# A change to a kernel

A Trainium2 kernel in raw Bass. Each change is traced through the code before it is run; then its result is given, and at the end why.

## The inputs

From the reference program:

~~~python
kernel_name = 'mk_flamingo_gated_d2_seqx_r8_370c61'
~~~

The reference program's inputs, by name, type and shape:

~~~text
x: float32 [64, 64, 128]
ctx_1024: float32 [64, 64, 128]
g_xattn: float32 [2]
g_ffn: float32 [2]
L0_xattn_wq_w: float32 [128, 128]
L0_xattn_wq_b: float32 [128]
L0_xattn_wk_w: float32 [128, 128]
L0_xattn_wk_b: float32 [128]
L0_xattn_wv_w: float32 [128, 128]
L0_xattn_wv_b: float32 [128]
L0_xattn_wo_w: float32 [128, 128]
L0_xattn_wo_b: float32 [128]
L0_ffn_Wg: float32 [128, 8]
L0_ffn_W1: float32 [8, 128, 256]
L0_ffn_W2: float32 [8, 128, 256]
L0_ffn_W3: float32 [8, 256, 128]
L1_xattn_w_sim: float32 [384]
L1_xattn_b_sim: float32 [1]
L1_xattn_W_qv: float32 [512, 128]
L1_xattn_b_qv: float32 [128]
L1_ffn_Wg: float32 [8, 128]
L1_ffn_bg: float32 [8]
L1_ffn_W1: float32 [8, 64, 128]
L1_ffn_W2: float32 [8, 128, 64]
~~~

## The kernel

This version passes the check below. Parts that the changes do not touch are left out, as marked.

~~~python
from contextlib import ExitStack
import numpy as np
import concourse.bass as bass
from concourse import mybir
F32 = mybir.dt.float32
BF16 = mybir.dt.bfloat16
F32R = mybir.dt.float32r
U32 = mybir.dt.uint32
ACT = mybir.ActivationFunctionType
ALU = mybir.AluOpType
AX = mybir.AxisListType.X
P = 128
D = 128
# ... lines 14 to 18 left out
E = 8
HID = 256
R = 64
SCALING = 2.0
# ... lines 23 to 37 stand in the diff
CH = TOKENS // P
UA = CH // 2
UH = UA // HALVES
UT = UH + 3
U4 = CH // 4
UG = U4 // HALVES
S_BANK, OWN_BANK = (7, 3), (3, 7)
LG_FIRST = 2
# ... lines 46 to 55 stand in the diff
def constants():
    c = np.zeros((P, C_N), np.float32)
    p = np.arange(P)
    c[:, C_ID:C_ID + P] = np.eye(P)
    c[p, C_KM + (p % 32) // DH] = 1
    c[p, C_VM + p // L] = 1
# ... lines 62 to 72 stand in the diff
    for h in range(2):
        a = ahead - h * half
        c[:, C_BD + h * NB:C_BD + (h + 1) * NB] = np.where((a >= 0) & (a < half), float(E) ** a, 0)
    far = np.zeros((2, P + 4 * P), np.float32)
    far[0, :L] = FAR
    far[1, L:P] = FAR
    k = np.arange(4 * P) % P
# ... lines 80 to 82 left out
def flamingo(nc, x, ctx_tok, ctx_t, wq, wk, wv, wo, cols, rows, gates, consts, far,
             f0_wg, f0_w12, f0_w3, wqv, f1_wg, f1_w1, f1_w2, out):
    with ExitStack() as stack:
        def sb(name, shape, dt=F32):
            return stack.enter_context(nc.sbuf_tensor(name, shape, dt))
# ... lines 88 to 91 left out
        cst = sb("cst", [P, C_N])
# ... lines 93 to 135 left out
        yb = sb("yb", [P, 4, D])
        zero = sb("zero", [P, D])
# ... lines 138 to 141 left out
        run = sb("run", [P, E])
        pos = sb("pos", [P, 2, E])
        ohp = sb("ohp", [P, 2, 2, E])
        rowu = sb("rowu", [P, 2, 4], U32)
        kept_row = sb("kept_row", [P, UA, 4])
        kept_e = sb("kept_e", [P, UA, 4])
        kept_w = sb("kept_w", [P, UA, 4])
        kept_dif = sb("kept_dif", [P, UA, 2])
        kept_pe2 = sb("kept_pe2", [P, UA, 2])
# ... lines 151 to 169 stand in the diff
        lg = sb("lg", [P, 4, E])
        top = sb("top", [P, 4, 8])
        idx = sb("idx", [P, 4, 8], U32)
# ... lines 173 to 206 left out
        f1w1_l = sb("f1w1_l", [P, E * R], F32R)
        xTh = sb("xTh", [P, 2, 4 * P], F32R)
# ... lines 209 to 214 stand in the diff
        def hqc(u):
            return (hqT[:], PT[:, 0, :])[u % 2]
        def ehqc(u):
            return (ehq[:], PT[:, 1, :])[u % 2]
# ... lines 219 to 226 stand in the diff
        ld_cT = [sem(f"ld_cT{i}") for i in range(2)]
        ld_cC = sem("ld_cC")
        sent_s = [sem(f"sent{i}") for i in range(2)]
        zeroed = sem("zeroed")
        ld_b = [sem(f"ld_b{i}") for i in range(4)]
        st_b = [sem(f"st_b{i}") for i in range(4)]
        back_s = [sem(f"back{i}") for i in range(3)]
# ... lines 234 to 236 left out
        def S(name):
            if name not in names:
                names[name] = sem(name)
            return names[name]
# ... lines 241 to 278 left out
        def blocks(eng, step, first, last):
# ... lines 280 to 283 left out
        def _(sp):
            sp.dma_start(xs[:, 0:4, :], x_v[:, 0:4, :]).then_inc(ld_x[0], 16)
            sp.dma_start(cst[:], consts).then_inc(ld_small, 16)
            sp.dma_start(colv[:], cols).then_inc(ld_small, 16)
            sp.dma_start(rowv[:], rows.partition_broadcast(P)).then_inc(ld_small, 16)
            sp.dma_start(gate[:], gates.partition_broadcast(P)).then_inc(ld_small, 16)
            sp.dma_start(farf[:], far).then_inc(ld_small, 16)
            for s in range(2):
                sp.dma_start(cT[:, s, 0:2 * P], ctx_t[:, 2 * P * s:2 * P * (s + 1)]).then_inc(ld_cT[s], 16)
            for i in range(1, 4):
                some = slice(X_FIRST[i], X_FIRST[i + 1])
                sp.dma_start(xs[:, some, :], x_v[:, some, :]).then_inc(ld_x[i], 16)
            sp.dma_start(f0w12_s[:], f0_w12).then_inc(ld_f0, 16)
            sp.dma_start(f0w3_s[:], f0_w3).then_inc(ld_f0, 16)
            sp.dma_start(wqv_s[:], wqv).then_inc(ld_c, 16)
            sp.dma_start(f1g_s[:], f1_wg).then_inc(ld_f1, 16)
# ... lines 300 to 312 stand in the diff
                sp.wait_ge(S("a_s"), NG * UA)
                sp.dma_start(QK[:, u, :].rearrange("p (c d) -> p c d", d=D), ctx_v[:, 4 * u:4 * u + 4, :]).then_inc(ld_cC, 16)
            def c_columns(u):
                sp.wait_ge(S("a_pt"), NG * UA)
                sp.dma_start(ctxT[:, u, :], ctx_t[:, 4 * P * u:4 * P * (u + 1)]).then_inc(ld_cC, 16)
            for u in range(UA - 2):
                sp.wait_ge(S("a_v"), u + 1)
# ... lines 320 to 345 stand in the diff
            sp.wait_ge(S("stored"), 16 * U4)
        @block.gpsimd
        def _(pool):
            start_at_one(pool, "gpsimd")
            for c, value in enumerate((EPS, 1.0, -0.5, float(np.e))):
# ... lines 351 to 353 left out
            nc.gpsimd.memset(zero[:], 0.0).then_inc(fill, 1)
            nc.gpsimd.memset(onb[:], 1.0).then_inc(fill, 1)
            nc.gpsimd.memset(chosen[:], 0.0).then_inc(fill, 1)
            nc.gpsimd.memset(QK[:, 0:U4 // 2, :], 0.0).then_inc(fill, 1)
            pool.dma_start(f0g_s[:], f0_wg).then_inc(ld_f0g, 16)
            pool.wait_ge(fill, 10)
            def rstd(k, u, n):
                pool.wait_ge(S(f"mv{k}"), 1 + u * n + n)
                h = k % 2
                nc.gpsimd.tensor_tensor(ve[:, h, 0:n], mv[:, h, 0:n, 1], half[:, 0:1].to_broadcast([P, n]), ALU.add).then_inc(S(f"ve{k // 3}"), 1)
                pool.wait_ge(S(f"ve{k // 3}"), stats_units[k] + u + 1)
                nc.gpsimd.tensor_copy(ln[:, bass.ds(u * n, n), 0], mv[:, h, 0:n, 0])
                nc.gpsimd.tensor_tensor(ln[:, bass.ds(u * n, n), 1], ve[:, h, 0:n], half[:, 2:3].to_broadcast([P, n]), ALU.pow).then_inc(S(f"ln{k}"), 1)
            def second_weight(u):
                pool.wait_ge(S("dif"), UA + u + 1)
                nc.gpsimd.tensor_tensor(pe2[:], half[:, 3:4].to_broadcast([P, 4]), dif[:], ALU.pow).then_inc(S("second"), 1)
# ... lines 370 to 374 left out
            def send(u, s, behind=None):
                wait_alone(pool, S("r_row"), u + 1)
                rows = xr_end if isinstance(u, int) and u == UA - 1 else xr[:, s]
                for k in range(2):
                    for c in range(2):
                        if behind:
                            pool.wait_ge(S("b_xt"), behind[2 * k + c])
                        nc.gpsimd.indirect_dma_start(sent, bass.IndirectOffsetOnAxis(ap=rowu[:, s, 2 * k + c:2 * k + c + 1], axis=0),
                                                     rows[:, c, :], None).then_inc(sent_s[s], 16)
            def fetch(u, columns, *behind):
                s = u % 3
                if columns[0] == 0:
                    if u >= 3:
                        pool.wait_ge(S("c_sum"), u * 2 - 3)
                    nc.gpsimd.tensor_copy(gidx[:, s, :].rearrange("p (a j) -> p a j", a=2), back[:, bass.ds(u * 2, 2), :]).then_inc(S("c_idx"), 1)
# ... lines 390 to 399 stand in the diff
            rstd(1, 0, 2)
            def w12_low(e):
                pool.wait_ge(S("w12_h"), e + 1)
                nc.gpsimd.tensor_tensor(f0w12_l[:, bass.ds(e, 1), :], f0w12_s[:, bass.ds(e, 1), :], f0w12_h[:, bass.ds(e, 1), :],
                                        ALU.subtract).then_inc(S("w12_l"), 1)
            def body_a(u, s, left):
# ... lines 406 to 445 stand in the diff
                pool.wait_ge(S("d_xhs"), u + 1)
                nc.gpsimd.tensor_tensor(xTl[:, u % 2, :], xT[:, u % 2, :], xTh[:, u % 2, :], ALU.subtract).then_inc(S("d_xls"), 1)
            fetch(4, range(4), ("c_s", 2), ("c_mt", 2), ("c_pt", 2), ("c_hc", 2))
            rstd(2, 3, 4)
            fetch(4, range(4, 6), ("c_s", 3), ("c_mt", 3))
            rstd(3, 0, 4)
            fetch(4, range(6, 8), ("c_pt", 3), ("c_hc", 3))
            fetch(5, range(2), ("c_s", 4), ("c_mt", 4))
# ... lines 454 to 488 left out
        def _(a):
# ... lines 490 to 548 left out
            def b_step(t, q, first, last):
                k = q % 2
                if last >= 0:
                    a.wait_ge(S("b_xt"), t + 1)
# ... lines 553 to 558 left out
                if first >= 2 and last >= -2:
                    a.wait_ge(S("b_at"), t - 1)
                    if first >= 4:
                        a.wait_ge(S("b_y"), t - 3)
# ... lines 563 to 570 stand in the diff
                nc.scalar.activation(xc(u), bank[5][:], ACT.Copy).then_inc(S("c_xts"), 1)
# ... lines 572 to 618 left out
            for t in range(NB + 3):
# ... lines 620 to 627 left out
                    r_xts(UA - 1)
# ... lines 629 to 635 stand in the diff
                    c_e3(1)
                if t == NB + 1:
                    c_exp(0, 0)
                if t == NB + 2:
                    c_nrm(0, 0)
                    c_bexp(0)
            b_store(NB - 1)
# ... lines 643 to 682 left out
        def _(v):
# ... lines 684 to 690 left out
            def moments(k, u, n):
                wait_alone(v, S(f"ln{k}"), 1 + u)
                wait_alone(v, S(f"bn{k // 3}"), CH * (k % 3) + u * n + n)
                for c in range(n):
                    nc.vector.bn_aggr(mv[:, k % 2, c, :], stat[:, k % 2, c, :]).then_inc(S(f"mv{k}"), 1)
# ... lines 696 to 726 left out
            nc.vector.tensor_copy(run[:], cst[:, C_RG:C_RG + E]).then_inc(S("r_run"), 1)
# ... lines 728 to 803 left out
            def r_experts(w):
                v.wait_ge(S("idx"), w * 2 + 2)
                nc.vector.tensor_copy(kept_experts(w), idx[:, 0:2, 0:2].rearrange("p c k -> p k c")).then_inc(S("r_kept"), 1)
            def r_hot(w):
                v.wait_ge(S("r_kept"), w + 1)
                nc.vector.tensor_tensor(oh[:, :, 0:2, :], iota.unsqueeze(1).unsqueeze(1).to_broadcast([P, 2, 2, E]),
                                        kept_experts(w).unsqueeze(3).to_broadcast([P, 2, 2, E]), ALU.is_equal).then_inc(S("oh"), 1)
            def denominator(u):
                v.wait_ge(S("second"), u + 1)
                nc.vector.tensor_scalar(den[:], pe2[:], 1.0, None, ALU.add).then_inc(S("den"), 1)
# ... lines 814 to 816 left out
            def first_weight(u):
                v.wait_ge(S("den"), u * 2 + 2)
                nc.vector.tensor_scalar(w1g[:], den[:], tg[:, 3:4], SCALING, ALU.mult, ALU.mult).then_inc(S("w"), 1)
            def second_weight(u):
                v.wait_ge(S("w"), u * 2 + 1)
                nc.vector.tensor_tensor(w2g[:], w1g[:], pe2[:], ALU.mult).then_inc(S("w"), 1)
            def r_ln(w, s):
                if not isinstance(w, int) or 2 <= w < UA - 1:
                    v.wait_ge(sent_s[s], (w - s) * 32)
                norm(w, 2, xr_end if isinstance(w, int) and w == UA - 1 else xr[:, s], "r_ln", 1)
            def r_mask(w):
                v.wait_ge(S("oh"), w + 1)
                nc.vector.tensor_tensor(chosen[:], oh[:, 0, 0:2, :], oh[:, 1, 0:2, :], ALU.add).then_inc(S("r_m"), 1)
# ... lines 830 to 837 stand in the diff
                v.wait_ge(S("r_pos"), w + 1)
                nc.vector.tensor_tensor(ohp[:], oh[:, :, 0:2, :], pos[:].unsqueeze(1).to_broadcast([P, 2, 2, E]), ALU.mult).then_inc(S("r_ohp"), 1)
                nc.vector.tensor_tensor(run[:], bank[3][:, RK + 2 * E:RK + 3 * E], run[:], ALU.add).then_inc(S("r_run"), 1)
            def r_sum(w):
                v.wait_ge(S("r_ohp"), w + 1)
                nc.vector.tensor_reduce(kept_row[:, bass.ds(w, 1), :].rearrange("p a j -> p (a j)"),
                                        ohp[:].rearrange("p k c e -> p (k c) e"), AX, ALU.add).then_inc(S("r_red"), 1)
            def r_keep(w, s):
                v.wait_ge(S("r_red"), w + 1)
                nc.vector.tensor_copy(rowu[:, s, :], kept_row[:, bass.ds(w, 1), :].rearrange("p a j -> p (a j)")).then_inc(S("r_row"), 1)
            n_table = [0]
            def then(ins):
                n_table[0] += 1
# ... lines 851 to 907 stand in the diff
                nc.vector.tensor_tensor(table[:, 0, words(h)], table[:, 0, words(h)], table[:, 2, words(h)], ALU.bitwise_or).then_inc(S("table"), 1)
# ... lines 909 to 926 stand in the diff
            def kept_inverses():
                v.wait_ge(S("kept_w"), UA // KEPT + 1)
                nc.vector.reciprocal(kept_den[:], kept_den[:]).then_inc(S("kept_w"), 1)
            def kept_first():
                v.wait_ge(S("kept_w"), UA // KEPT + 2)
                nc.vector.tensor_scalar(kept_w[:, :, 0:2], kept_den[:], tg[:, 2:3], None, ALU.mult).then_inc(S("kept_w"), 1)
            def kept_other():
                v.wait_ge(S("kept_w"), UA // KEPT + 3)
# ... lines 935 to 941 stand in the diff
                    r_pos(u - 3)
# ... lines 943 to 945 left out
                if has(u + 3):
                    wait(v, S("a_xt"), u + 2)
                    if isinstance(u, int):
# ... lines 949 to 952 left out
                if isinstance(u, int) and -2 <= u < 2:
# ... lines 954 to 958 left out
                    a_vs(u, s)
# ... lines 960 to 978 stand in the diff
                    t_before()
# ... lines 980 to 986 stand in the diff
                    logits(1, u - 2, 2, bank[3][:, 2 * P:2 * P + 2 * E].rearrange("p (c e) -> p c e", e=E))
# ... lines 988 to 1008 left out
            def b_step(t, q, first, last):
                k = q % 2
                if last >= 0:
                    v.wait_ge(S("b_xts"), t + 1)
                    nc.vector.tensor_tensor(xbl[:, k, :], bank[4][:, 0:P], xbh[:, k, :], ALU.subtract).then_inc(S("b_xls"), 1)
# ... lines 1014 to 1024 left out
            def comb(u, k, a):
# ... lines 1026 to 1032 left out
                for c in range(2):
                    xk = xs[:, u * 4 + (2 * a + c), :]
                    last = nc.vector.scalar_tensor_tensor(xk, yg[:, s, 4 * a + 2 * k + c, :],
# ... lines 1036 to 1100 left out
            for t in range(NB + 3):
# ... lines 1102 to 1125 left out
                if t == 10:
                    r_pos(n)
# ... lines 1128 to 1157 stand in the diff
                    nc.vector.tensor_tensor(f1w1_l[:], f1w1_s[:], f1w1_h[:], ALU.subtract).then_inc(prep, 1)
                if t == 36:
# ... lines 1160 to 1165 left out
                    kept_other()
                if t == 27:
# ... lines 1168 to 1195 stand in the diff
            c_br(0)
            c_wrow(0)
# ... lines 1198 to 1203 left out
            def d_gate(u, s, k):
# ... lines 1205 to 1208 left out
                nc.vector.tensor_tensor(hgg[:, k % 2, :].rearrange("p (e r) -> p e r", r=R),
                                        hg[:, k % 2, :].rearrange("p (e r) -> p e r", r=R),
                                        cmb[:, s, k, :].unsqueeze(2).to_broadcast([P, E, R]), ALU.mult).then_inc(S("d_hgg"), 1)
            def d_acc(u, k):
                v.wait_ge(S("d_y"), 1 + u * 4 + (k + 1))
                xk = xs[:, u * 4 + k, :]
                nc.vector.tensor_tensor(xk, bank[(6, 0)[k % 2]][:, 0:D], xk, ALU.add).then_inc(S("d_x"), 1)
            def d_share(u):
                v.wait_ge(S("oh"), UA + u * 2 + 2)
                v.wait_ge(S("w"), u * 2 + 2)
                for h, w in enumerate((w1g, w2g)):
                    nc.vector.tensor_tensor(oh[:, h], oh[:, h], w[:].unsqueeze(2).to_broadcast([P, 4, E]), ALU.mult).then_inc(S("ohw"), 1)
# ... lines 1221 to 1368 left out
        def _(pe):
            start_at_one(pe, "tensor")
            mm = nc.tensor.matmul
# ... lines 1372 to 1436 left out
            def r_x(w, s):
                pe.wait_ge(S("r_ln"), w + 1)
                pe.wait_ge(S("r_run"), w + 1)
                rows = xr_end if isinstance(w, int) and w == UA - 1 else xr[:, s]
                transposes("r_xt", bank[3], lambda c: rows[:, c, :], 2)
            def r_lg(w):
                pe.wait_ge(S("r_xts"), w + 1)
                for c in range(2):
                    last = mm(bank[3][:, 2 * P + E * c:2 * P + E * (c + 1)], xT[:, 1, P * c:P * (c + 1)], f0g_s[:], start=True, stop=True)
                last.then_inc(S("lgp"), 1)
            def r_rank(w):
                pe.wait_ge(S("r_m"), w + 1)
                of = [bank[3][:, RK + E * c:RK + E * (c + 1)] for c in range(3)]
                mm(of[0], upb[:], chosen[:, 0, :], start=True, stop=True)
                mm(of[1], onb[:], chosen[:, 0, :], start=True, stop=False)
                mm(of[1], upb[:], chosen[:, 1, :], start=False, stop=True)
# ... lines 1453 to 1464 stand in the diff
            def it_a(u, s):
# ... lines 1466 to 1468 left out
                if isinstance(u, int) and u == UT + 1:
                    pe.wait_ge(S("table"), 1)
# ... lines 1471 to 1507 left out
            pe.wait_ge(S("table"), 1)
            pe.wait_ge(ld_f0, 32)
            pe.wait_ge(S("w12_l"), E)
            words = {}
            def block_of(turn):
                return max(TURN * turn - 3, 0)
            def load_word(turn):
                if block_of(turn) >= NW:
                    pe.wait_ge(S("table"), 2)
# ... lines 1517 to 1521 left out
            def b_step(t):
                q, first, last = t % TURN, min(t, TURN), NB - 1 - t
                k = q % 2
                if last >= 0:
# ... lines 1526 to 1528 left out
                    transposes("b_xt", bank[4], lambda c: xb[:, q % 4, :], 1)
                if first >= 1 and last >= -1:
                    e = expert(t, 1)
                    pe.wait_ge(S("b_xls"), t)
                    high, low = (w[:, bass.ds(e, 1), :].rearrange("p e n -> p (e n)") for w in (f0w12_h, f0w12_l))
# ... lines 1534 to 1540 stand in the diff
                    if first >= 3:
# ... lines 1542 to 1555 left out
            for t in range(4 * TURN):
# ... lines 1557 to 1569 left out
                if t == 6:
# ... lines 1571 to 1577 stand in the diff
                pe.wait_ge(S("c_ln"), u + 1)
                transposes("c_xt", bank[5], lambda c: xn[:, s, c, :], 4)
            def c_s(u, s):
                pe.wait_ge(ld_cC, 32 * U4)
# ... lines 1582 to 1594 left out
            def c_mt(u):
                pe.wait_ge(S("c_mcol"), u + 1)
                mm(bank[OWN_BANK[u // UG]][:, P:2 * P], mcol[:].rearrange("p c r -> p (c r)"), ident, start=False, stop=True).then_inc(S("c_mt"), 1)
# ... lines 1598 to 1626 left out
            def it_c(u, end):
# ... lines 1628 to 1653 left out
                    d_lg(first, 0)
# ... lines 1655 to 1668 stand in the diff
            c_pt(0, 0)
# ... lines 1670 to 1672 left out
            pe.wait_ge(S("b_ys"), NB)
# ... lines 1674 to 1683 left out
            def d_h(u, s, k):
# ... lines 1685 to 1690 left out
                mm(o, low, f1w1_h[:], start=False, stop=True).then_inc(S("d_h"), 1)
# ... lines 1692 to 1782 left out
~~~

## The check

Each version is built for the chip and then run in the instruction-level simulator with its race detector on. The run must end, and the outputs must be finite and agree with the reference within bounds. A version can fail by a data race, a semaphore race, a deadlock, NaN or inf, wrong values, a read of memory that it has not written, or a refusal by the build. The simulator fills memory that was never written with NaN and refuses most reads of bytes that still belong to an earlier tile.

## Change 1, to the kernel above

~~~diff
--- before.py
+++ after.py
@@ -23,15 +23,18 @@
 TOKENS = 64 * L
 EPS = 1e-5
 HALVES = 2
-REGION = TOKENS // HALVES + P
+REGION = TOKENS + P
 ROWS = E * REGION + E * P
 TURN = 8
 PACK = 10
 RK = 2 * P + 2 * E
 TB = RK + 4 * E
-NBH = 2 * TOKENS // HALVES // P + E
-NB = HALVES * NBH
-NW = NBH - 3
+PAIRS = 2 * TOKENS // P
+NB = PAIRS + E - 1
+NBF = PAIRS // HALVES - (E - 1)
+NBH = PAIRS // HALVES + E
+NW = NBF - PACK + 1
+NS = 3 * E
 WRITTEN = {1: "a_x", 2: "c_sum", 3: "c_x"}
 WRITES = {1: 1, 2: 2, 3: 1}
 FAR = -1e30
@@ -46,10 +49,13 @@
 X_FIRST = (0, 4, 12, 20, CH)
 stats_units = {0: 0, 1: U4, 2: U4 + UA, 3: 0}
 gated = {1: 0, 3: UA}
+TAIL = 16
+CTX = 22
+COMB = 53
 KEPT = UA // 4
 BQ, BK, BV, W1S, W2S, W3S = range(6)
-C_ID, C_KM, C_VM, C_IO, C_BI, C_UP, C_RG, C_TR, C_P, C_RW, C_MK, C_BD = (
-    0, 128, 132, 134, 142, 144, 272, 288, 352, 354, 356, 358)
+C_ID, C_KM, C_VM, C_IO, C_BI, C_UP, C_RG, C_RC, C_TR, C_P, C_RW, C_RE, C_ST, C_BD = (
+    0, 128, 132, 134, 142, 144, 272, 280, 288, 352, 353, 354, 356, 380)
 C_N = C_BD + 2 * NB
 R_BO, R_BQV, R_BG = 0, 128, 256
 R_N = 264
@@ -62,11 +68,12 @@
     c[:, C_IO:C_IO + E] = np.arange(E)
     c[p, C_BI + p // L] = 1
     c[:, C_UP:C_UP + P] = p[:, None] < p[None, :]
-    for h in range(HALVES):
-        c[:, C_RG + h * E:C_RG + (h + 1) * E] = h * ROWS + np.arange(E) * REGION
-        c[:, C_P + h] = p - h * NBH
-        c[:, C_RW + h] = (p - h * NBH) * P + h * ROWS
-    c[:, C_MK] = p < NBH
+    c[:, C_RG:C_RG + E] = np.arange(E) * REGION
+    c[:, C_RC:C_RC + E] = np.arange(E) * REGION - (P - 1)
+    c[:, C_P] = p
+    c[:, C_RW] = p * P
+    c[:, C_RE] = E * REGION
+    c[:, C_ST:C_ST + NS] = np.where(np.arange(NS) % E == E - 1, 1 - E, 1)
     c[:, C_TR:C_TR + E * E] = (np.arange(E)[:, None] >= np.arange(E)[None, :]).reshape(-1)
     ahead = p[:, None] - np.arange(NB)[None, :]
     half = PACK // 2
@@ -151,19 +158,28 @@
         kept_den = sb("kept_den", [P, UA, 2])
         back = sb("back", [P, UA, 4], U32)
         cnt = sb("cnt", [P, E], U32)
-        cntf = sb("cntf", [P, E])
-        nbf = sb("nbf", [P, E])
+        full = sb("full", [P, E])
+        full1 = sb("full1", [P, E])
+        rest = sb("rest", [P, E])
         trn = sb("trn", [P, E, E])
         cs = sb("cs", [P, E])
-        shift = sb("shift", [P, HALVES, E])
+        starts = sb("starts", [P, NS + 1])
+        rows_at = sb("rows_at", [P, NS + 1])
+        steps_at = sb("steps_at", [P, 2, NS])
+        back_by = sb("back_by", [P, 2 * E + 1])
+        back_step = sb("back_step", [P, 2 * E])
+        back_at = sb("back_at", [P, 2 * E])
+        gf = sb("gf", [P, E])
         ge = sb("ge", [P, E])
+        gs = sb("gs", [P, NS])
+        sd = sb("sd", [P, 2, NS])
         ej = sb("ej", [P, 1])
         en = sb("en", [P, HALVES])
         cn = sb("cn", [P, 1])
+        en_cn = sb("en_cn", [P, 2])
         first_row = sb("first_row", [P, HALVES])
         table = sb("table", [1, 3, NB], U32)
-        tail = sb("tail", [1, HALVES, E], U32)
-        eqd = sb("eqd", [P, 4 * UH, E])
+        tail = sb("tail", [1, E], U32)
         bkf = sb("bkf", [P, 4 * UH])
         gidx = sb("gidx", [P, 3, 8], U32)
         yg = sb("yg", [P, 3, 8, D])
@@ -209,6 +225,7 @@
         xTl = sb("xTl", [P, 2, 4 * P], F32R)
         hg = sb("hg", [P, 2, E * R])
         hgg = sb("hgg", [P, 2, E * R])
+        eqd = hgg[:, 0, :].rearrange("p (j c) -> p j c", c=2 * E)
         hT = PT[:, 0:2, :]
         def xc(u):
             return (xT[:, 0, :], xT[:, 1, :], PT[:, 2, :], PT[:, 3, :])[u % UG]
@@ -219,8 +236,8 @@
         ident = cst[:, C_ID:C_ID + P]
         iota = cst[:, C_IO:C_IO + E]
         bank = [stack.enter_context(nc.psum_tensor(f"bank{i}", [P, 512], F32)) for i in range(8)]
-        sent = nc.dram_tensor("sent", (HALVES * ROWS, D), F32, kind="Internal").ap()
-        done = [nc.dram_tensor(f"done{h}", (NBH * P, D), F32, kind="Internal").ap() for h in range(HALVES)]
+        sent = nc.dram_tensor("sent", (ROWS, D), F32, kind="Internal").ap()
+        done = nc.dram_tensor("done", (NB * P, D), F32, kind="Internal").ap()
         ld_x = [sem(f"ld_x{i}") for i in range(4)]
         ld_small, ld_attn, ld_f0g, ld_f0, ld_c, ld_f1 = (
             sem(n) for n in ("ld_small", "ld_attn", "ld_f0g", "ld_f0", "ld_c", "ld_f1"))
@@ -300,13 +317,17 @@
             sp.dma_start(f1w1_s[:], f1_w1).then_inc(ld_f1, 16)
             sp.dma_start(f1w2_s[:], f1_w2).then_inc(ld_f1, 16)
             def half_sent(h):
-                sp.wait_ge(zeroed, 16 * E * HALVES)
-                sp.wait_ge(S("tails"), 16 * E * (h + 1))
+                if h == 1:
+                    sp.wait_ge(zeroed, 16 * E * 2)
                 sp.wait_ge(S("table"), h + 1)
                 for i in range(2):
                     sp.wait_ge(sent_s[i], 32 * UH * (h + 1))
             def first_of(t):
-                return sp.value_load(table[0:1, 1, t:t + 1], min_val=0, max_val=HALVES * ROWS - P)
+                return sp.value_load(table[0:1, 1, t:t + 1], min_val=0, max_val=ROWS - P)
+            def zero_after(e):
+                sp.wait_ge(S("tail"), 1)
+                r = sp.value_load(tail[0:1, e:e + 1], min_val=e * REGION, max_val=e * REGION + TOKENS)
+                sp.dma_start(sent[bass.ds(r, P), :], zero[:]).then_inc(zeroed, 16)
             def b_load(t, r):
                 sp.dma_start(xb[:, t % 4, :], sent[bass.ds(r, P), :]).then_inc(ld_b[t % 4], 16)
             def c_tokens(u):
@@ -320,26 +341,27 @@
                 sp.dma_start(cT[:, u % 2, 0:2 * P], ctx_t[:, 2 * P * (u + 2):2 * P * (u + 3)]).then_inc(ld_cT[u % 2], 16)
                 if u == 1:
                     sp.wait_ge(fill, 10)
-                    for h in range(HALVES):
-                        for e in range(E):
-                            r = h * ROWS + E * REGION + P * e
-                            sp.dma_start(sent[r:r + P, :], zero[:]).then_inc(zeroed, 16)
+                    for e in range(E):
+                        r = E * REGION + P * e
+                        sp.dma_start(sent[r:r + P, :], zero[:]).then_inc(zeroed, 16)
             half_sent(0)
             for t in range(4):
                 b_load(t, first_of(t))
             r = first_of(4)
             for t in range(4, NB):
-                if t == NBH:
+                if t == NBF:
                     half_sent(1)
                     r = first_of(t)
                 sp.wait_ge(S("b_xt"), t - 3)
                 b_load(t, r)
-                if t + 1 < NB and t + 1 != NBH:
+                if t + 1 < NB and t + 1 != NBF:
                     r = first_of(t + 1)
-                if 10 <= t < 10 + 4 * U4 and t % 4 == 2:
-                    c_columns((t - 10) // 4)
-                if 10 <= t < 10 + 4 * U4 and t % 4 == 0:
-                    c_tokens((t - 10) // 4)
+                if TAIL <= t < TAIL + E:
+                    zero_after(t - TAIL)
+                if CTX <= t < CTX + 4 * U4 and t % 4 == 2:
+                    c_columns((t - CTX) // 4)
+                if CTX <= t < CTX + 4 * U4 and t % 4 == 0:
+                    c_tokens((t - CTX) // 4)
             with sp.Fori(0, U4, 1) as u:
                 sp.wait_ge(S("d_x"), 1 + u * 4 + 4)
                 sp.dma_start(out_v[:, bass.ds(u * 4, 4), :], xs[:, bass.ds(u * 4, 4), :]).then_inc(S("stored"), 16)
@@ -390,10 +412,10 @@
                     wait_alone(pool, S("c_idx"), u + 1)
                 for i, j in enumerate(columns):
                     if u < UG:
-                        pool.wait_ge(S("b_xt"), NBH + 5 + 35 * (8 * u + j) // 32)
+                        pool.wait_ge(S("b_xt"), NBH + 5 + 7 * (8 * u + j) // 8)
                     else:
                         pool.wait_ge(S(behind[i][0]), behind[i][1])
-                    nc.gpsimd.indirect_dma_start(yg[:, s, j, :], None, done[u // (U4 // HALVES)],
+                    nc.gpsimd.indirect_dma_start(yg[:, s, j, :], None, done[0:NBH * P, :] if u < UG else done,
                                                  bass.IndirectOffsetOnAxis(ap=gidx[:, s, j:j + 1], axis=0)).then_inc(back_s[s], 16)
             with pool.Fori(0, U4) as u:
                 rstd(0, u, 4)
@@ -406,40 +428,30 @@
                 if left:
                     rstd(1, u + 1, 2)
                 send(u, s)
-            def zero_after(h):
-                pool.wait_ge(S("tail"), h + 1)
-                for e in range(E):
-                    r = pool.value_load(tail[0:1, h, e:e + 1], min_val=h * ROWS + e * REGION,
-                                        max_val=h * ROWS + e * REGION + TOKENS // HALVES)
-                    pool.dma_start(sent[bass.ds(r, P), :], zero[:]).then_inc(S("tails"), 16)
             with pool.Fori(0, E // 2) as i:
                 for s in range(2):
                     body_a(i * 2 + s, s, 2)
                     w12_low(i * 2 + s)
             for u in range(E, UA - 3):
                 body_a(u, u % 2, UA - 1 - u)
-                if u == UH + 1:
-                    zero_after(0)
             rstd(1, UA - 2, 2)
             rstd(1, UA - 1, 2)
             send(UA - 3, 1, (4, 5, 6, 7))
-            send(UA - 2, 0, (9, 11, 13, 15))
-            send(UA - 1, 1, (17, 19, 21, 23))
-            zero_after(1)
+            send(UA - 2, 0, (8, 9, 10, 11))
+            send(UA - 1, 1, (12, 13, 14, 15))
             kept_seconds()
             def returned(h):
                 pool.wait_ge(S("back"), h + 1)
                 for k in range(4):
-                    pool.wait_ge(st_b[k], 16 * (NBH // 4) * (h + 1))
+                    stored = range(k, (NBH, NB)[h], 4)
+                    pool.wait_ge(st_b[k], 16 * len(stored))
             returned(0)
             fetch(0, range(8))
             fetch(1, range(8))
-            fetch(2, range(2))
             rstd(2, 0, 4)
-            fetch(2, range(2, 8))
-            fetch(3, range(1))
+            fetch(2, range(8))
             rstd(2, 1, 4)
-            fetch(3, range(1, 8))
+            fetch(3, range(8))
             rstd(2, 2, 4)
             returned(1)
             def low_part(u):
@@ -563,8 +575,7 @@
                     nc.scalar.activation(aT[:, k], bank[6][:, 0:2 * P].rearrange("p (j n) -> p j n", n=P), ACT.Copy).then_inc(S("b_ats"), 1)
             def b_store(t):
                 a.wait_ge(S("b_ys"), t + 1)
-                r = (t % NBH) * P
-                a.dma_start(done[t // NBH][r:r + P, :], yb[:, t % 4, :]).then_inc(st_b[t % 4], 16)
+                a.dma_start(done[P * t:P * (t + 1), :], yb[:, t % 4, :]).then_inc(st_b[t % 4], 16)
             def c_xts(u):
                 a.wait_ge(S("c_xt"), u + 1)
                 wait(a, S("c_y"), u - 3)
@@ -629,7 +640,7 @@
                 if t == 8:
                     a.wait_ge(ld_f1, 48)
                     nc.scalar.activation(f1w1_h[:], f1w1_s[:], ACT.Copy).then_inc(S("w1_h"), 1)
-                if t == NB - 11:
+                if t == NB - 8:
                     c_e3(0)
                     c_xts(0)
                 if t == NB:
@@ -830,8 +841,6 @@
             def r_pos(w):
                 v.wait_ge(S("r_rank"), w + 1)
                 v.wait_ge(S("r_run"), w + 1)
-                if isinstance(w, int) and w >= UH:
-                    v.wait_ge(S("r_new"), 1)
                 nc.vector.tensor_tensor(pos[:], bank[3][:, RK:RK + 2 * E].rearrange("p (c e) -> p c e", e=E),
                                         run[:].unsqueeze(1).to_broadcast([P, 2, E]), ALU.add).then_inc(S("r_pos"), 1)
             def r_own(w):
@@ -851,57 +860,105 @@
                 ins.then_inc(S("steps"), 1)
             def stepped():
                 v.wait_ge(S("steps"), n_table[0])
-            def t_count(h):
-                v.wait_ge(S("r_run"), UH * (h + 1) + 1)
-                nc.vector.tensor_copy(tail[:, h, :], run[0:1, :]).then_inc(S("tail"), 1)
-                then(nc.vector.tensor_tensor(cntf[:], run[:], cst[:, C_RG + h * E:C_RG + (h + 1) * E], ALU.subtract))
-                stepped()
-                if h == 0:
-                    v.wait_ge(S("tail"), 1)
-                    nc.vector.tensor_copy(run[:], cst[:, C_RG + E:C_RG + 2 * E]).then_inc(S("r_new"), 1)
-                then(nc.vector.tensor_scalar(cnt[:], cntf[:], float(P - 1), None, ALU.add))
-            def t_blocks():
-                stepped()
+            def t_full():
+                v.wait_ge(S("r_run"), UH + 1)
+                then(nc.vector.tensor_tensor(cnt[:], run[:], cst[:, C_RG:C_RG + E], ALU.subtract))
+                stepped()
+            def t_full_blocks():
                 then(nc.vector.tensor_scalar(cnt[:], cnt[:], 7, None, ALU.logical_shift_right))
                 stepped()
-                then(nc.vector.tensor_copy(nbf[:], cnt[:]))
-            def t_ends():
-                stepped()
-                then(nc.vector.tensor_tensor(trn[:], nbf[:].unsqueeze(1).to_broadcast([P, E, E]),
+                then(nc.vector.tensor_copy(full[:], cnt[:]))
+            def summed(blocks):
+                stepped()
+                then(nc.vector.tensor_tensor(trn[:], blocks[:].unsqueeze(1).to_broadcast([P, E, E]),
                                              cst[:, C_TR:C_TR + E * E].rearrange("p (e f) -> p e f", f=E), ALU.mult))
+            def t_full_ends():
+                summed(full)
+                stepped()
+                then(nc.vector.tensor_reduce(starts[:, 1:E + 1], trn[:], AX, ALU.add))
+            def t_owner():
+                stepped()
+                then(nc.vector.tensor_tensor(ge[:], cst[:, C_P:C_P + 1].to_broadcast([P, E]), starts[:, 1:E + 1], ALU.is_ge))
+                stepped()
+                then(nc.vector.tensor_reduce(ej[:], ge[:], AX, ALU.add))
+            def t_expert():
+                then(nc.vector.tensor_tensor(gf[:], ge[:], full[:], ALU.mult))
+                stepped()
+                then(nc.vector.tensor_scalar(en[:, 0:1], ej[:], float(E - 1), None, ALU.min))
+            def t_before():
+                then(nc.vector.tensor_reduce(cn[:], gf[:], AX, ALU.add))
+                stepped()
+            def t_first():
+                then(nc.vector.scalar_tensor_tensor(cn[:], cn[:], -float(P), cst[:, C_RW:C_RW + 1], ALU.mult, ALU.add))
+                stepped()
+                nc.vector.scalar_tensor_tensor(first_row[:, 0:1], ej[:], float(REGION), cn[:], ALU.mult, ALU.add).then_inc(S("t_col"), 1)
+            def t_runs():
+                nc.vector.memset(starts[:, 0:1], 0.0)
+                nc.vector.memset(back_by[:, 0:1], 0.0)
+                then(nc.vector.tensor_scalar(starts[:, E + 1:2 * E + 1], iota, starts[:, E:E + 1], 1.0, ALU.add, ALU.add))
+                nc.vector.tensor_copy(rows_at[:, 0:E], cst[:, C_RG:C_RG + E])
+                nc.vector.tensor_copy(rows_at[:, NS:NS + 1], cst[:, C_RE:C_RE + 1])
+                then(nc.vector.scalar_tensor_tensor(rows_at[:, E:2 * E], full[:], float(P), cst[:, C_RG:C_RG + E], ALU.mult, ALU.add))
+            def t_run_rows():
+                stepped()
+                then(nc.vector.tensor_scalar(rows_at[:, 2 * E:NS], rows_at[:, E:2 * E], float(P), None, ALU.add))
+                nc.vector.tensor_copy(steps_at[:, 0, :], cst[:, C_ST:C_ST + NS])
+                then(nc.vector.tensor_scalar(full1[:], full[:], 1.0, None, ALU.add))
+            def back_first(h):
+                stepped()
+                then(nc.vector.scalar_tensor_tensor(back_by[:, 1:2 * E + 1].rearrange("p (e c) -> p c e", c=2),
+                                                    starts[:, E * h:E * (h + 2)].rearrange("p (c e) -> p c e", e=E), -float(P),
+                                                    rows_at[:, E * h:E * (h + 2)].rearrange("p (c e) -> p c e", e=E), ALU.mult, ALU.add))
+                nc.vector.tensor_copy(back_at[:].rearrange("p (e c) -> p c e", c=2), rows_at[:, E * h:E * (h + 2)].rearrange("p (c e) -> p c e", e=E))
+                stepped()
+                then(nc.vector.tensor_tensor(back_step[:], back_by[:, 1:2 * E + 1], back_by[:, 0:2 * E], ALU.subtract))
+            def t_run_steps():
+                stepped()
+                then(nc.vector.tensor_tensor(steps_at[:, 1, :], rows_at[:, 1:NS + 1], rows_at[:, 0:NS], ALU.subtract))
+                stepped()
+                then(nc.vector.scalar_tensor_tensor(steps_at[:, 1, 0:E], full[:], -float(P), steps_at[:, 1, 0:E], ALU.mult, ALU.add))
+                then(nc.vector.tensor_scalar(steps_at[:, 1, E:2 * E], steps_at[:, 1, E:2 * E], -float(P), None, ALU.add))
+            def t_all():
+                v.wait_ge(S("r_run"), UA + 1)
+                nc.vector.tensor_copy(tail[:], run[0:1, :]).then_inc(S("tail"), 1)
+                then(nc.vector.tensor_tensor(cnt[:], run[:], cst[:, C_RC:C_RC + E], ALU.subtract))
+                stepped()
+                then(nc.vector.tensor_scalar(cnt[:], cnt[:], 7, None, ALU.logical_shift_right))
+                stepped()
+                then(nc.vector.tensor_copy(rest[:], cnt[:]))
+            def t_rest():
+                stepped()
+                then(nc.vector.tensor_tensor(rest[:], rest[:], full1[:], ALU.subtract))
+                stepped()
+                then(nc.vector.tensor_scalar(rest[:], rest[:], 0.0, None, ALU.max))
+            def t_rest_sums():
+                summed(rest)
+                then(nc.vector.scalar_tensor_tensor(steps_at[:, 1, 2 * E:NS], rest[:], -float(P), steps_at[:, 1, 2 * E:NS], ALU.mult, ALU.add))
                 stepped()
                 then(nc.vector.tensor_reduce(cs[:], trn[:], AX, ALU.add))
-            def t_owner(h):
-                stepped()
-                then(nc.vector.tensor_tensor(ge[:], cst[:, C_P + h:C_P + h + 1].to_broadcast([P, E]), cs[:], ALU.is_ge))
-                stepped()
-                then(nc.vector.tensor_reduce(ej[:], ge[:], AX, ALU.add))
-            def t_expert(h):
-                stepped()
-                then(nc.vector.tensor_tensor(ge[:], ge[:], nbf[:], ALU.mult))
-                then(nc.vector.tensor_scalar(en[:, h:h + 1], ej[:], float(E - 1), None, ALU.min))
-                if h == 1:
-                    stepped()
-                    then(nc.vector.scalar_tensor_tensor(en[:, 1:2], en[:, 0:1], cst[:, C_MK:C_MK + 1], en[:, 1:2], ALU.mult, ALU.add))
-            def t_before():
-                stepped()
-                then(nc.vector.tensor_reduce(cn[:], ge[:], AX, ALU.add))
-                then(nc.vector.tensor_tensor(cs[:], cs[:], nbf[:], ALU.subtract))
-            def t_first(h):
-                stepped()
-                then(nc.vector.scalar_tensor_tensor(cn[:], cn[:], -float(P), cst[:, C_RW + h:C_RW + h + 1], ALU.mult, ALU.add))
-                then(nc.vector.scalar_tensor_tensor(shift[:, h, :], cs[:], float(P), cst[:, C_RG + h * E:C_RG + (h + 1) * E],
-                                                    ALU.mult, ALU.subtract))
-                stepped()
-                nc.vector.scalar_tensor_tensor(first_row[:, h:h + 1], ej[:], float(REGION), cn[:], ALU.mult, ALU.add).then_inc(S("t_col"), 1)
+            def t_rest_ends():
+                stepped()
+                then(nc.vector.tensor_scalar(starts[:, 2 * E + 1:NS + 1], cs[:], starts[:, 2 * E:2 * E + 1], None, ALU.add))
+                stepped()
+                then(nc.vector.tensor_tensor(gs[:], cst[:, C_P:C_P + 1].to_broadcast([P, NS]), starts[:, 1:NS + 1], ALU.is_ge))
+            def t_steps():
+                stepped()
+                then(nc.vector.tensor_tensor(sd[:], gs[:].unsqueeze(1).to_broadcast([P, 2, NS]), steps_at[:], ALU.mult))
+                stepped()
+                then(nc.vector.tensor_reduce(en_cn[:], sd[:], AX, ALU.add))
+            def t_last():
+                stepped()
+                nc.vector.tensor_copy(en[:, 1:2], en_cn[:, 0:1])
+                nc.vector.tensor_tensor(first_row[:, 1:2], en_cn[:, 1:2], cst[:, C_RW:C_RW + 1], ALU.add).then_inc(S("t_col"), 1)
             def words(h):
                 return slice(0, NW) if h == 0 else slice(NW, NB)
             def t_read(h):
-                n = words(h).stop - words(h).start
+                n, blocks = words(h).stop - words(h).start, (slice(0, NBF), slice(NBF, NB))[h]
+                m = blocks.stop - blocks.start
                 v.wait_ge(S("t_row"), h + 1)
-                nc.vector.tensor_copy(table[:, 1, h * NBH:(h + 1) * NBH], bank[3][0:1, TB:TB + NBH])
+                nc.vector.tensor_copy(table[:, 1, blocks], bank[3][0:1, TB:TB + m])
                 then(nc.vector.tensor_copy(table[:, 0:3:2, words(h)],
-                                           bank[3][0:1, TB + NBH:TB + NBH + 2 * n].rearrange("p (k j) -> p k j", k=2)))
+                                           bank[3][0:1, TB + m:TB + m + 2 * n].rearrange("p (k j) -> p k j", k=2)))
                 stepped()
                 then(nc.vector.tensor_scalar(table[:, 2, words(h)], table[:, 2, words(h)], 3 * PACK // 2, None, ALU.logical_shift_left))
                 stepped()
@@ -909,18 +966,18 @@
             def half_of(tile, h):
                 return tile[:, UH * h:UH * (h + 1), :].rearrange("p a j -> p (a j)")
             def back_which(h):
-                v.wait_ge(S("r_kept"), UH * (h + 1))
                 v.wait_ge(S("r_red"), UH * (h + 1))
-                then(nc.vector.tensor_tensor(eqd[:], half_of(kept_e, h).unsqueeze(2).to_broadcast([P, 4 * UH, E]),
-                                             iota.unsqueeze(1).to_broadcast([P, 4 * UH, E]), ALU.is_equal))
+                stepped()
+                then(nc.vector.tensor_tensor(eqd, half_of(kept_row, h).unsqueeze(2).to_broadcast([P, 4 * UH, 2 * E]),
+                                             back_at[:].unsqueeze(1).to_broadcast([P, 4 * UH, 2 * E]), ALU.is_ge))
             def back_shift(h):
                 stepped()
-                then(nc.vector.tensor_tensor(eqd[:], eqd[:], shift[:, h, :].unsqueeze(1).to_broadcast([P, 4 * UH, E]), ALU.mult))
+                then(nc.vector.tensor_tensor(eqd, eqd, back_step[:].unsqueeze(1).to_broadcast([P, 4 * UH, 2 * E]), ALU.mult))
             def back_row(h):
                 stepped()
-                then(nc.vector.tensor_reduce(bkf[:], eqd[:], AX, ALU.add))
-                stepped()
-                nc.vector.tensor_tensor(half_of(back, h), half_of(kept_row, h), bkf[:], ALU.add).then_inc(S("back"), 1)
+                then(nc.vector.tensor_reduce(bkf[:], eqd, AX, ALU.add))
+                stepped()
+                nc.vector.tensor_tensor(half_of(back, h), half_of(kept_row, h), bkf[:], ALU.subtract).then_inc(S("back"), 1)
             def kept_denominators():
                 v.wait_ge(S("kept_w"), UA // KEPT)
                 nc.vector.tensor_scalar(kept_den[:], kept_pe2[:], 1.0, None, ALU.add).then_inc(S("kept_w"), 1)
@@ -935,7 +992,7 @@
                 nc.vector.tensor_tensor(kept_w[:, :, 2:4], kept_w[:, :, 0:2], kept_pe2[:], ALU.mult).then_inc(S("kept_w"), 1)
             def it_a(u, s):
                 if isinstance(u, int) and u == UT:
-                    t_count(0)
+                    t_full()
                 if isinstance(u, int) and u == UT + 1:
                     t_read(0)
                 if has(u - 3):
@@ -960,19 +1017,19 @@
                 if has(u + 1):
                     a_max(u + 1, 0)
                 if isinstance(u, int) and u == UT:
-                    t_blocks()
+                    t_full_blocks()
                 if has(u + 1):
                     a_sub(u + 1, 1 - s, 0)
                 if isinstance(u, int) and u == UT:
-                    t_ends()
+                    t_full_ends()
                 if has(u + 1):
                     a_max(u + 1, 1)
                 if isinstance(u, int) and u == UT:
-                    t_owner(0)
+                    t_owner()
                 if has(u + 1):
                     a_sub(u + 1, 1 - s, 1)
                 if isinstance(u, int) and u == UT:
-                    t_expert(0)
+                    t_expert()
                 if has(u + 1):
                     a_max(u + 1, 2)
                 if isinstance(u, int) and u == UT:
@@ -980,7 +1037,7 @@
                 if has(u + 1):
                     a_sub(u + 1, 1 - s, 2)
                 if isinstance(u, int) and u == UT:
-                    t_first(0)
+                    t_first()
                 if has(u - 1):
                     a_x(u - 1)
                 if has(u - 2):
@@ -1128,30 +1185,40 @@
                     r_own(n)
                     v.wait_ge(sent_s[1], 32 * (UA - 2))
                     kept(n)
+                if t == 6:
+                    t_runs()
+                    t_run_rows()
+                if t == 9:
+                    t_run_steps()
                 if t == 11:
-                    t_count(1)
+                    t_all()
                 if t == 12:
-                    t_blocks()
-                    t_ends()
+                    t_rest()
                 if t == 13:
-                    t_owner(1)
-                    t_expert(1)
+                    t_rest_sums()
                 if t == 14:
-                    t_before()
-                    t_first(1)
-                if t == 17:
+                    t_rest_ends()
+                if t == 15:
+                    t_steps()
+                if t == 16:
+                    t_last()
+                if t == 18:
                     t_read(1)
-                if t == 18:
+                if t == 19:
+                    back_first(0)
+                if t == 20:
                     back_which(0)
-                if t == 19:
+                if t == 21:
                     back_shift(0)
-                if t == 20:
+                if t == 22:
                     back_row(0)
-                if t == 21:
+                if t == 23:
+                    back_first(1)
+                if t == 24:
                     back_which(1)
-                if t == 22:
+                if t == 26:
                     back_shift(1)
-                if t == 23:
+                if t == 28:
                     back_row(1)
                 if t == 25:
                     v.wait_ge(S("w1_h"), 1)
@@ -1168,28 +1235,30 @@
                     v.wait_ge(ld_c, 16)
                     nc.vector.tensor_scalar(wqv_g[:], wqv_s[:], tg[:, 1:2], None, ALU.mult).then_inc(prep, 1)
                 for u in range(3):
-                    if t == 56 + 9 * u:
+                    first = COMB + 8 * u
+                    if t == first:
                         comb(u, 0, 0)
-                    if t == 57 + 9 * u:
+                    if t == first + 1:
                         comb(u, 0, 1)
-                    if t == 58 + 9 * u:
+                    if t == first + 2:
                         comb(u, 1, 0)
-                    if t == 59 + 9 * u:
+                    if t == first + 3:
                         comb(u, 1, 1)
-                    if t == 60 + 9 * u:
+                    if t == first + 4:
                         sums(2, u, 4)
-                    if t == 61 + 9 * u:
+                    if t == first + 5:
                         moments(2, u, 4)
-                if t == 65:
+                if t == COMB + 7:
                     norm(0, 4, xn[:, 0], "c_ln", 2)
-                if t == NB - 9:
+                if t == NB - 6:
                     c_rmx(0)
                     c_nmx(0)
-                if t == NB - 7:
+                if t == NB - 4:
                     c_bm(0)
                     c_bsub(0)
-                if t == NB - 4:
+                if t == NB - 3:
                     norm(1, 4, xn[:, 1], "c_ln", 2)
+            moments(2, 2, 4)
             c_rsm(0, 0)
             both(3, 0)
             c_bs(0)
@@ -1453,12 +1522,13 @@
                 mm(of[2], onb[:], chosen[:, 0, :], start=True, stop=False)
                 mm(of[2], onb[:], chosen[:, 1, :], start=False, stop=True).then_inc(S("r_rank"), 1)
             def t_row(h):
-                n = NW if h == 0 else NB - NW
+                n, blocks = NW if h == 0 else NB - NW, ((0, NBF), (NBF, NB))[h]
+                m = blocks[1] - blocks[0]
                 pe.wait_ge(S("t_col"), h + 1)
-                mm(bank[3][0:1, TB:TB + NBH], first_row[:, h:h + 1], cst[:, C_ID + h * NBH:C_ID + (h + 1) * NBH], start=True, stop=True)
+                mm(bank[3][0:1, TB:TB + m], first_row[:, h:h + 1], cst[:, C_ID + blocks[0]:C_ID + blocks[1]], start=True, stop=True)
                 for k in range(2):
                     w = C_BD + k * NB + h * NW
-                    last = mm(bank[3][0:1, TB + NBH + n * k:TB + NBH + n * (k + 1)], en[:, h:h + 1], cst[:, w:w + n], start=True, stop=True)
+                    last = mm(bank[3][0:1, TB + m + n * k:TB + m + n * (k + 1)], en[:, h:h + 1], cst[:, w:w + n], start=True, stop=True)
                 last.then_inc(S("t_row"), 1)
             pe.wait_ge(S("r_prep"), 1)
             pe.wait_ge(ld_f0g, 16)
@@ -1534,7 +1604,7 @@
                     mm(bank[1 - k][:], xbh[:, 1 - k, :], high, start=True, stop=False)
                     mm(bank[1 - k][:], xbh[:, 1 - k, :], low, start=False, stop=False)
                     mm(bank[1 - k][:], xbl[:, 1 - k, :], high, start=False, stop=True).then_inc(S("b_hg"), 1)
-                if q == TURN // 2 and t + TURN // 2 <= NB:
+                if q == TURN // 2 and t + TURN // 2 <= NB + 2:
                     load_word(t // TURN + 1)
                 if first >= 2 and last >= -2:
                     pe.wait_ge(S("b_act"), t - 1)
@@ -1571,7 +1641,7 @@
                     r_lg(UA - 1)
                 if t == 9:
                     r_rank(UA - 1)
-                if t == 16:
+                if t == 17:
                     t_row(1)
             pe.wait_ge(prep, 10)
             def c_xt(u, s):
@@ -1655,14 +1725,14 @@
                 c_y(u, s, 3)
             for t in range(4 * TURN, NB + 3):
                 b_step(t)
-                if t == NB - 12:
+                if t == NB - 9:
                     c_xt(0, 0)
-                if t == NB - 10:
+                if t == NB - 7:
                     c_s(0, 0)
                     c_own(0)
-                if t == NB - 8:
+                if t == NB - 5:
                     c_mt(0)
-                if t == NB - 3:
+                if t == NB - 2:
                     c_xt(1, 1)
             unread(6, 6)
             c_s(1, 1)
~~~

### Trace

1. Hunks in the diff's order, no judgement.
- Constants: REGION covers all tokens; NB, NBH and NW are redefined; PAIRS, NBF, NS, TAIL, CTX and COMB are new.
- `cst` columns: C_RC, C_RE and C_ST are new, and C_RG and C_P become single.
- SBUF: `full`, `starts`, `rows_at`, `steps_at`, `back_*` and others are new; `eqd` becomes a view of `hgg[:, 0, :]`.
- DRAM: there is one `sent` and one `done`.
- SP: `half_sent`, `zero_after` on `tail` and `zeroed`, the restart at NBF, and ctx loads from CTX.
- Pool: the `b_xt` thresholds in `fetch` and `send`, `returned`, and the fetch order.
- ScalarE: `b_store` rows and the t of `c_e3`/`c_xts`.
- VectorE: table steps, back mapping, comb times.
- PE: `t_row`, the `load_word` condition, and the t of `c_*`.

2. Sizes. The shape of `x`, [64, 64, 128], and `TOKENS = 64 * L` give L = 64, so TOKENS = 4096, CH = 32, UA = 16, UH = 8, U4 = 8, UG = 4. Then PAIRS = 64, NB = 71, NBF = 25, NBH = 40, NW = 16, NS = 24, REGION = 4224, ROWS = 34816. `C_ST` spans 356..379 and `C_BD` begins at 380, so no columns overlap. The new C_N is 522.

3. Are the first 25 blocks safe before half 1 is sent? Half 0 has 4096 pairs, so the sum of floors is at least 32 - 7 = 25. These are full blocks, written by the first eight sends, and `half_sent(0)` waits 256 on each `sent_s`. Words 0..15 look ten blocks ahead, reaching 24. Turn 3 starts at block 21, at least NW, and so waits for `table` 2. The first block set needs no zeroed rows.

4. Are tails zeroed in time? SP at t = 16..23 runs `zero_after(0..7)` after v's `t_all` at step 11. `zeroed` receives 8 + 8 DMAs, that is 256, and `half_sent(1)` waits `16 * E * 2` = 256. A zero run starts at the final count, beyond every sent row, so it is disjoint from the sends and full-block loads. Idle blocks land in E*REGION rows, which are zeroed too.

5. Table arithmetic. Run j has offset rows_at[j] - P*starts[j]. The steps subtract P*full, P*1 and P*rest. The expert step is 1, with -7 at j = 7, 15, 23. Boundary t = starts[8] gives 7 - 7 = expert 0 and row full[0]*P. The result is consistent.

6. Do the new vector steps read unfinished data? `t_expert` has no leading `stepped()`, but `ge` was already waited for inside `t_owner`, and a `stepped()` precedes the use of `ej`. `back_at` is copied without an increment, but a later incremented instruction, `back_step`, follows it on the same engine before the `stepped()` in `back_which`. The Trainium skill calls VectorE's queue strict FIFO. `eqd` is 32 * 16 = 512 elements, exactly one `hgg` slot; its printed users come in phase D.

7. PSUM extent for `t_row(1)`: TB = 304, m = 46, n = 55, end 304 + 46 + 110 = 460, under 512. PE runs it after step 17, v's `t_col` comes after step 16, `t_read(1)` runs at step 18, and PE waits for `table` 2 at step 20. The order is acyclic.

8. Back mapping. Half 0 uses runs 0..15 and half 1 uses runs 8..23; `back_at` rises within each expert. Half 0 uses at most 32 + 8 = 40 blocks, matching `done[0:NBH * P, :]`. `returned(1)` waits 18, 18, 18, 17 stores times 16, which agrees with 71 blocks.

9. `load_word`: at t = 68, 68 + 4 = 72 <= 73, so turn 9 is loaded at block 69 for steps 72 and 73. That closes. For the ctx loads, t = 22..53 gives eight columns and eight tokens, so 256 on `ld_cC`.

10. PE `c_xt(0,0)` at step 62 follows v's norm at 60; scalar 63, PE 64, v 65, PE 66, v 67 keep their sequence. The new `moments(2, 2, 4)` after the loop covers 53 + 16 + 5 = 74, outside range(74).

11. Pool's `fetch` thresholds: `pool.wait_ge(S("b_xt"), NBH + 5 + 7 * (8 * u + j) // 8)` for u < 4. First trip, u = 0, j = 0: 45. A middle trip, u = 2, j = 0: 45 + 112 // 8 = 59. u = 3, j = 6: 45 + 210 // 8 = 45 + 26 = 71. Last trip, u = 3, j = 7: 45 + 217 // 8 = 45 + 27 = 72.

12. How high does `b_xt` go? PE increments it through `transposes("b_xt", bank[4], ...)` under `if last >= 0`, with last = NB - 1 - t, so for t = 0..70. Could it start at one, as the `mv` and `ln` waits suggest for those names? SP reuses slot t % 4 after `sp.wait_ge(S("b_xt"), t - 3)`, which is exactly block t - 4 transposed when counting from zero. ScalarE waits `t + 1` before using block t. A start at one would let both pass a block early, so the count begins at 0. One increment per block gives a maximum of 71. The body of `transposes` is not printed, but the same waits fix one increment per call. The earlier formula had 45 + 35 * 31 // 32 = 78 against 80 blocks, so it was reachable.

13. Consequence: `fetch(3, range(8))` reaches j = 7 and Pool waits for 72 for ever. The last gather of yg for u = 3, `rstd(2, 2, 4)`, `returned(1)` and `fetch(4, ...)` stand behind it on Pool. The later vector work for those units lacks its data, and SP's `S("stored")` count of 16*U4 cannot be reached. PE cannot supply another `b_xt`, because its block loop ends with 71. No data value or schedule changes this.

14. Weighing. Block tables, zero tails and back mapping closed on the printed lines. The one certain fault is the threshold 72 over a semaphore that ends at 71, met on every schedule once the blocks have run. Hidden lines could hold a race or a space refusal, but nothing printed points to one. The forecast is a hang on Pool in `fetch(3, ...)`, j = 7.

Verdict before the run: it deadlocks (chance of passing: 5 in 100).

### Result

The version deadlocked.

~~~text
DeadlockException: Deadlock detected!
simulate(): machine quiescent with 63 timeline(s) still parked — deadlock:
  core 0 I-10861: parked on SemWait { wait: SyncWait { sync_type: semaphore, id: 241, ant_name: Some("c_wrow"), wait_mode: sem_ge_imm, wait_value: Some(1), wait_reg: None }, receive_overhead_ns: 29 }
  core 0 I-12084: parked on SemWait { wait: SyncWait { sync_type: semaphore, id: 138, ant_name: Some("d_x"), wait_mode: sem_ge_reg, wait_value: None, wait_reg: Some("SP_tmp_1333") }, receive_overhead_ns: 0 }
  core 0 I-1828: parked on SemWait { wait: SyncWait { sync_type: semaphore, id: 134, ant_name: Some("b_xt"), wait_mode: sem_ge_imm, wait_value: Some(72), wait_reg: None }, receive_overhead_ns: 8 }
  core 0 I-3219: parked on SemWait { wait: SyncWait { sync_type: semaphore, id: 200, ant_name: Some("c_hq"), wait_mode: sem_ge_imm, wait_value: Some(1), wait_reg: None }, receive_overhead_ns: 8 }
[cut]
~~~

## Trying a fix

Steps 11 to 13 found this fault. The `b_xt` line, parked at 72, is Pool's wait in `fetch(3, range(8))` at j = 7, while PE ends `b_xt` at 71. The lines for `c_wrow`, `d_x` and `c_hq` are likely downstream; the list is cut. A repair must keep every threshold within NB, best by deriving the slope from it.

~~~diff
--- before.py
+++ after.py
@@ -413,5 +413,5 @@
                 for i, j in enumerate(columns):
                     if u < UG:
-                        pool.wait_ge(S("b_xt"), NBH + 5 + 7 * (8 * u + j) // 8)
+                        pool.wait_ge(S("b_xt"), NBH + 5 + (NB - NBH - 5) * (8 * u + j) // (8 * UG))
                     else:
                         pool.wait_ge(S(behind[i][0]), behind[i][1])
~~~

The slope becomes 26 over 32, so the thresholds run from 45 to 45 + 26 * 31 // 32 = 70, and PE reaches 71. Gathers may start earlier, but `returned(0)` guards the rows read and `c_sum` guards the reused slot of u = 3. No memory is added. `rstd(2, 1, 4)` needs only vector step 66, so that order closes. The deadlock may have hidden a fault in phase C or D, or wrong values from the new table. Chance of passing: 77 in 100.

The patched version passed the check.

The run confirms that thresholds of 45 to 70 let the kernel end with right values and no reported race; the patched version was not run on a chip. The patch cures the fault and adds no order; it gives up only the later pacing that a slope of 7/8 gave most gathers. "needs only vector step 66" leaves out that `rstd(2, 1, 4)` also stands behind `fetch(2, range(8))`, whose thresholds reach 63. That `c_sum` guards the slot rests on left-out lines.

## Why change 1 failed

The deciding rule comes from the code: a wait for at least a count must not exceed the total of its increments. Before the change the same kind of wait had its highest threshold at 45 + 35 * 31 // 32 = 78, against 80 blocks, so it was always reached. A chip would hang too, since the Trainium skill's page on debugging hangs lists unsatisfiable semaphore waits as a cause (not run).

The trace in hindsight. The forecast was right. Steps 11 and 12 decided it, and they hold. Step 12 rested on the left-out body of `transposes`: it inferred one increment per block and a start from zero out of the SP wait `t - 3` and the ScalarE wait `t + 1`. The parked wait fits that count. Step 9 rested on partly left-out lines of `load_word`. The first result names no race, and its run did not end, so it tests the closings in steps 3 to 10 only in part; the patched version's pass supports them in the simulator.

To carry over. When a change shrinks a loop's block count, evaluate every wait threshold computed from the trip indices at its last trip, and compare it with the total increments the shortened loop can make.
